# A change to a kernel

A Trainium2 kernel in raw Bass. Each change is traced through the code before it is run; then its result is given, and at the end why.

## The inputs

From the reference program:

~~~python
kernel_name = 'mk_adaln_ffn_d2_seqx_r8_7a10b1'
~~~

The reference program's inputs, by name, type and shape:

~~~text
x: float32 [128, 32, 128]
cond_8: float32 [128, 8]
L0_cond_W_base: float32 [128, 128]
L0_cond_b_base: float32 [128]
L0_cond_As: float32 [8, 16, 128]
L0_cond_Bs: float32 [8, 128, 16]
L0_ffn_weight: float32 [128, 128]
L0_ffn_gamma: float32 [128]
L0_ffn_beta: float32 [128]
L1_cond_skill_gate: float32 [8, 128, 512]
L1_cond_skill_up: float32 [8, 128, 512]
L1_cond_skill_down: float32 [8, 512, 128]
L1_cond_shared_gate: float32 [128, 512]
L1_cond_shared_up: float32 [128, 512]
L1_cond_shared_down: float32 [512, 128]
L1_ffn_w_gate: float32 [384, 128]
L1_ffn_w_up: float32 [384, 128]
L1_ffn_w_down: float32 [128, 384]
~~~

## The kernel

This version passes the check below. Parts that the changes do not touch are left out, as marked.

~~~python
from contextlib import ExitStack
import concourse.bass as bass
from concourse import mybir
F32 = mybir.dt.float32
F32R = mybir.dt.float32r
BF16 = mybir.dt.bfloat16
I32 = mybir.dt.int32
I16 = mybir.dt.int16
U16 = mybir.dt.uint16
U32 = mybir.dt.uint32
ALU = mybir.AluOpType
ACT = mybir.ActivationFunctionType
X = mybir.AxisListType.X
XY = mybir.AxisListType.XY
ADD, SUB, MUL = ALU.add, ALU.subtract, ALU.mult
T = 32
E = 8
PT = 16
NT = 30
WIDE = 6
NARROW = 14
NM = WIDE + NARROW
NSLOT = PT * NT
XR = 4
DW = 136
RM = 12582912.0
J0 = 2
WRING = 5
class Waits:
    def __init__(self, e):
        self.e, self.passed = e, {}
    def wait_ge(self, sem, n):
        if n > self.passed.get(sem.name, 0):
            self.e.wait_ge(sem, n)
            self.passed[sem.name] = n
def program(nc, x, cond, Wb, bb, As, Bs, fw, gamma, beta, sg, su, sd, hg, hu, hd, wg, wu, wd, out):
    ctx = ExitStack()
    with ctx:
        base = 16512
        off = [base]
        def at(name, shape, dt, o=None):
            n = 2 if dt in (BF16, I16, U16) else 4
            for d in shape[1:]:
                n *= d
            n = (n + 31) // 32 * 32
            if o is None:
                o = off[0]
                off[0] += n
            assert o + n <= 229344, (name, o + n)
            return nc.alloc_sbuf_tensor_at(name, shape, dt, offset=o)
        def sem(name):
            return ctx.enter_context(nc.semaphore(name))
        ps = ctx.enter_context(nc.psum_tensor("ps", [128, 4096], F32))
        bank = [ps[:, 512 * i:512 * i + 512] for i in range(8)]
        X1 = at("X1", [128, T, 128], F32)
        WT = at("WT", [128, 2, 2, 512], F32R, base)
        identF = at("identF", [128, 128], F32)
        WQ = at("WQ", [128, 9, 128], F32)
        S = at("S", [128, 192], F32)
# ... lines 60 to 64 left out
        WD = at("WD", [128, 2, E * 512], F32R)
        Wr = at("Wr", [128, 3, 2, 2, 512], F32R)
        RX = off[0]
        XT = at("XT", [128, 2, T, 128], F32R)
        C = at("C", [128, T * DW], F32)
        RH = off[0]
# ... lines 71 to 74 left out
        RQ = off[0]
# ... lines 76 to 78 left out
        RS = off[0]
        SHh = [at(f"SHh{m}", [128, 512], F32R) for m in range(2)]
        SHl = [at(f"SHl{m}", [128, 512], F32R) for m in range(2)]
        SD = at("SD", [128, 2, 512], F32R)
# ... lines 83 to 98 left out
        stg = at("stg", [128, 8, 512], F32)
# ... lines 100 to 119 left out
        ST = at("ST", [128, 2, 8], F32)
        KC = at("KC", [128, 8], F32)
        assert off[0] <= RH, off[0] - RH
        off[0] = RH
        wst = at("wst", [128, WRING, 2, 512], F32R)
        WbTh = at("WbTh", [128, 128], F32R)
        WbTl = at("WbTl", [128, 128], F32R)
        AsTh = at("AsTh", [128, 128], F32R)
        AsTl = at("AsTl", [128, 128], F32R)
        BT = at("BT", [128, 128], F32)
        w2T = at("w2T", [128, 128], F32)
        grow = at("grow", [1, 3, 128], F32)
        KS = at("KS", [128, 4, 2, 12], F32)
        RT = at("RT", [128, 8, 8], F32)
# ... lines 134 to 145 left out
        U = at("U", [128, 3, 4096], F32, R1 + 49152)
        G = at("G", [128, 3, 4096], F32, RH)
        tS = at("tS", [128, 4, 1024], F32, R1)
        U_i = at("U_i", [128, 3, 4096], I16, R1)
        UA = at("UA", [128, 12, 1024], I16, R1 + 16384)
# ... lines 151 to 154 left out
        xscr = nc.dram_tensor("xscr", (128, T * 128), F32, kind="Internal").ap()
        wscr = nc.dram_tensor("wscr", (E * 128, 2048), F32, kind="Internal").ap()
        s_cond, s_as, s_wb, s_bs = sem("s_cond"), sem("s_as"), sem("s_wb"), sem("s_bs")
        s_x = [sem(f"s_x{i}") for i in range(5)]
        s_rows, s_fw, s_wq = sem("s_rows"), sem("s_fw"), sem("s_wq")
        s_stg = [sem(f"s_stg{i}") for i in range(8)]
        s_wst = [sem(f"s_wst{i}") for i in range(WRING)]
        s_wr = [sem(f"s_wr{i}") for i in range(3)]
        s_wz, d_ov = sem("s_wz"), sem("d_ov")
        s_xs = [sem(f"s_xs{i}") for i in range(2)]
        s_xr, s_ob, s_zero = sem("s_xr"), sem("s_ob"), sem("s_zero")
        k_const, d_const = sem("k_const"), sem("d_const")
        p_xt, p_wt, p_rows, p_hid, p_z, p_var, p_rst, p_route, p_w2 = (
            sem(n) for n in ("p_xt", "p_wt", "p_rows", "p_hid", "p_z", "p_var", "p_rst", "p_route", "p_w2"))
        a_exp, a_xh, a_wt, a_rows, a_sq, a_zg, a_beta, a_whi = (
            sem(n) for n in ("a_exp", "a_xh", "a_wt", "a_rows", "a_sq", "a_zg", "a_beta", "a_whi"))
        d_xl, d_wt, d_rows, d_hid, d_var, d_xn, d_mx1 = (
            sem(n) for n in ("d_xl", "d_wt", "d_rows", "d_hid", "d_var", "d_xn", "d_mx1"))
        d_rt, d_w2, d_hot, d_absw, d_place, d_parts, d_tern, d_ord, d_et = (
            sem(n) for n in ("d_rt", "d_w2", "d_hot", "d_absw", "d_place", "d_parts", "d_tern", "d_ord", "d_et"))
        k_tab, d_tab, p_tab = sem("k_tab"), sem("d_tab"), sem("p_tab")
        k_wlo, k_rst = sem("k_wlo"), sem("k_rst")
        d_col, p_max, d_top = sem("d_col"), sem("p_max"), sem("d_top")
        d_sc = sem("d_sc")
        a_q, d_q, p_q, d_x1, p_x1t, a_xt, d_xt = (
            sem(n) for n in ("a_q", "d_q", "p_q", "d_x1", "p_x1t", "a_xt", "d_xt"))
        a_wdh, k_wdl, a_wt2 = sem("a_wdh"), sem("k_wdl"), sem("a_wt2")
        p_sg, p_su, a_sg, d_sh, a_shh, d_shl, k_shl, p_sd, a_sy, d_sy = (
# ... lines 183 to 195 left out
        QSC, XSC, XIV, XPQ = 1, 2, 3, 4
        GSC, GIV, GIX, GPQ, GPR, USC, UIV, UIX = range(5, 13)
        YSC, YIV, YIX, OUS, OUR, OSC, ORC, OIX = range(13, 21)
        RMC, ONE = S4[:, 36:37], S4[0:1, 40:41]
        A0, A1, AZ, AV, AR = (bank[0], bank[1]), bank[2], bank[3], bank[4], (bank[5], bank[7])
        BG, BU, BY, BX = (bank[0], bank[1]), (bank[2], bank[3]), (bank[4], bank[5]), (bank[6], bank[7])
        NG, NR, HK = 2 * E, 2 * E + 3, 4 * J0
        IOTA, PART, TRI0, IDENT, TRI, CTR, HALVES, MEAN, NONE, PLACES = 3, 4, 5, 6, 7, 8, 9, 10, 11, 12
        SPLITS = (0, 2, 2, 2, 2, 2, 2, 2, 2, 3, 0, 0)
        LARGEST = {10: 0, 12: 1, 14: 2, 18: 3, 22: 4, 26: 5, 30: 6, 33: 7}
        WDS = {8: (0,), 10: (1, 2), 11: (3, 4)}
        WTURN = (20, 22, 24)
        SPAN = {"": slice(0, 512), "a": slice(0, 256), "b": slice(256, 512)}
        def stored(k):
            return 16 * len(range(k, NG, WRING))
        WHY = "made from the slots' rows alone"
        def on_pool(m):
            return m < 4 or (HK <= m <= 29 and m % 2 == 0)
        def low_at(m):
            return (k_shl if on_pool(m) else d_shl), sum(on_pool(x) == on_pool(m) for x in range(m + 1))
        def c_there(j):
            return (a_ci, j + 1) if j < 3 else (k_ci, j - 2)
        def c_low_there(j):
            return (k_xcl, j // 2 - 1) if j in (5, 7) else (d_xcl, (1, 2, 3, 4, 5, 0, 6)[j])
        def cols(j):
            return slice(512 * j, 512 * j + 512)
        def wide_c(A):
            return A.rearrange("p (t b) -> p t b", t=4)
        def group(j):
            return C[:, 4 * DW * j:4 * DW * (j + 1)].rearrange("p (t b) -> p t b", t=4)[:, :, 0:128]
        def spot(r):
            return C[:, bass.ds(r, T, step=DW)]
        def place(n):
            return (n if n < HK else n + 2) % 4
        def half(q, h):
            return slice(256 * (q % 2) + 128 * h, 256 * (q % 2) + 128 * h + 128)
        TILES = [16, 17, 0, 18, 19, 1, 20, 21, 2, 22, 23, 3, 24, 25, 4, 26, 27, 5, 28, 29]
        def size(i):
            return 16 if TILES[i] < 16 else 12
        def pair(s):
            return s % 2
        def rows(A, s, b=0):
            return A[:, 2 * b:2 * b + 2, 0:T * size(s // 2)]
        def x_half(a, j):
            return XT[:, a, 4 * j:4 * j + 4, :].rearrange("p t b -> p (t b)")
        SX, IX, SU, IU, SG_, IG, SGQ, S2, I2, S3, I3, SXQ, SGR, TMP, MXC, MXG, MXU, MX2, MX3, RC = range(44, 64)
        GM, UM, G2M, OM = 66, 78, 90, 104
        def col(k):
            return S[:, k:k + 1]
        def slot(s):
            return ps[:, 1024 * s:1024 * s + 1024]
        def sloti(s):
            return slot(s).bitcast(I32)
        def pc(p):
            return slice(1024 * p, 1024 * p + 1024)
        HALF = {"": slice(0, 1024), "a": slice(0, 512), "b": slice(512, 1024)}
        ORDER = [(q, jp) for jp in range(4) for q in range(3)]
        PIECE = [4 * q + jp for q, jp in ORDER]
        POOLED = (3, 6, 9)
# ... lines 255 to 257 left out
        PE_ORDER = "u0 u1 gt gsp u2 u3 u4 u5 u6 u7 u8 u9 u10 u11 ut usp".split()
        ACT_ORDER = ("e0 e1 q0 e2 s0 e3 e4 q1 e5 s1 q2 e6 s2 e7 s3 e8 q4 e9 s4 e10 q5 e11 s5 q7 s6 q8 s7 q10 s8 A4 s9 A7 "
                     "s10 q11 A2 s11a A10 s11b A5 A1 A9 A8 A3 A6 A0 Q0 Q1 Q2 Q3 Q4 Q5 Q6 Q7 Q8 Q9 Q10 A11 Q11").split()
        DVE_ORDER = ("gtop gsc r0 r1 r2 r3 y0 m0 r5 r4 y1 r6 m1 y2 r8 r7 r9 y4 r10 r11 um y5 utop m2 usc m4 y7 m3 m5 y8 m7 "
                     "m6 m8 y10 m10 y11b y11a m9 m11a m11b").split()
        POOL_ORDER = "q6 t0 q3 t1 t2 q9 t3 t4 y3 t5 t6 t7 y6 t8 t9 t10 y9 t11a t11b v0 v1 v2 v3 v4 v5 v6 v7 v8 v9 v10 v11".split()
        OF = {0: 2, 1: 3, 2: 2, 4: 3, 5: 2, 7: 1, 8: 3, 10: 2, 11: 0}
        def nth(order, step):
            return sum(k[0] == step[0] and k[1:2].isdigit() for k in order[:order.index(step) + 1])
        def pooled_nth(step):
            return sum(k[0] == step[0] and int(k[1:]) in POOLED for k in POOL_ORDER[:POOL_ORDER.index(step) + 1] if k[1:].isdigit())
        def part(j, a_, b_):
            return ps[:, 1536 * (j % 2):1536 * (j % 2) + 1536].bitcast(I32).rearrange("p (q n) -> p q n", q=3)[:, :, 128 * a_:128 * b_]
        PARTS = [(0, 1, 2, 3, 4), (0, 2, 4)] + 6 * [(0, 4)]
        OPARTS = [sum(len(x) - 1 for x in PARTS[:j + 1]) for j in range(8)]
        def o_part(j, t):
            return (OPARTS[j - 1] if j else 0) + sum(x <= t for x in PARTS[j][:-1])
        def home(j, t):
            return bank[0 if (j, t // 2) == (7, 1) else 6 + j % 2]
        block = ctx.enter_context(nc.Block())
        @block.tensor
        def _(e):
            w = Waits(e)
            def turn(o_, i_):
                return e.transpose(o_, i_, identF[:, :])
            def mm(o_, l, r, start=True, stop=True):
                return e.matmul(o_, l, r, start=start, stop=stop, skip_group_check=True)
            def busy(k, B, w_, x_):
                for _ in range(k):
                    mm(B, w_, x_)
            def turn_max(k, B, src):
                w.wait_ge(d_col, k + 1)
                turn(B[0:1, 0:128], src).then_inc(p_max, 1)
            def spread_max(k, B):
                w.wait_ge(d_top, k + 1)
                mm(B[:, 128:129], ONE.broadcast_to([1, 128]), S4[0:1, 41 + k:42 + k]).then_inc(p_max, 1)
# ... lines 294 to 297 left out
            turn(bank[6][:, 384:512], w2r[:, :]).then_inc(p_w2, 1)
            def hidden(i):
                b = i % 3
                w.wait_ge(a_xh, i + 1)
                w.wait_ge(d_wt, 1)
                if i >= 1:
                    w.wait_ge(d_hid, i)
                mm(A1, AsTh[:, :], xTh[:, b, :], True, False)
                mm(A1, AsTl[:, :], xTh[:, b, :], False, False)
                w.wait_ge(d_xl, i + 1)
                mm(A1, AsTh[:, :], xTl[:, b, :], False, True).then_inc(p_hid, 1)
            def turns(i):
                w.wait_ge(s_x[0 if i == 0 else (i + 2) // 2], 16)
                if i >= 2:
                    w.wait_ge(d_xl, i - 1)
                for t in range(4):
                    last = turn(A0[i % 2][:, 128 * t:128 * t + 128], X1[:, 4 * i + t, :])
                last.then_inc(p_xt, 1)
            for n in range(12):
# ... lines 317 to 331 left out
                if n == 2:
                    hidden(1)
                    w.wait_ge(s_bs, 16)
                    mm(AV[:, 0:128], bsr[:, :], ctr[:, :]).then_inc(p_rows, 1)
                    w.wait_ge(d_rows, 2)
                    w.wait_ge(a_wt, 2)
# ... lines 338 to 355 left out
                if n == 1:
                    w.wait_ge(d_hot, 1)
                    w.wait_ge(k_const, TRI)
                    mm(bank[6][:, 0:8], tri[:, :], S[:, 64:72])
                    mm(bank[6][:, 8:16], ones[:, :], S[:, 64:72]).then_inc(p_route, 1)
                if n == 4:
                    w.wait_ge(d_absw, 1)
                    mm(bank[6][:, 16:17], ones[:, :], S[:, 10:11]).then_inc(p_route, 1)
                if n == 6:
                    w.wait_ge(d_place, 2)
                    mm(bank[6][0:1, 0:NSLOT], bcF[:, :], Pm[:, :]).then_inc(p_route, 1)
                if n == 8:
                    w.wait_ge(d_parts, 2)
                    w.wait_ge(d_ord, 1)
                    mm(bank[6][:, 18:20], ones[:, :], S[:, 46:48])
                    turn(bank[6][:, 384:512], tpos[:, :]).then_inc(p_route, 1)
                if n > 2 and n - 1 < 8:
                    hidden(n - 1)
                i = n - 2
                if 0 <= i < 8:
# ... lines 376 to 378 left out
                    if i >= 1:
                        w.wait_ge(d_var, i)
                    for t in range(4):
                        last = mm(AV[:, t:t + 1], sq[:, i % 2, 128 * t:128 * t + 128], KC[:, 4:5])
                    last.then_inc(p_var, 1)
                i = n - 3
                if 0 <= i < 8:
                    w.wait_ge(k_rst, i + 1)
                    w.wait_ge(d_rows, 3)
                    if i >= 2:
                        w.wait_ge(d_xn, i - 1)
                    for t in range(4):
                        B = A0[1] if i == 7 and t >= 2 else AR[i % 2]
# ... lines 392 to 400 left out
            w.wait_ge(d_tab, 1)
            w.wait_ge(d_var, 8)
            mm(bank[4][0:1, 0:NSLOT], ones[:, 0:1], tmpQ[:, :]).then_inc(p_tab, 1)
            w.wait_ge(k_tab, 3)
            mm(bank[3][:, 0:NSLOT], ones[:, :], tmpP[:, :], True, False)
            mm(bank[3][:, 0:NSLOT], ones[:, :], iof[:, :], False, True).then_inc(p_tab, 1)
            def shared_up(n):
                j, q, b = n // 4, n % 4, n % 2
                ws = slice(128 * q, 128 * q + 128)
                w.wait_ge(d_xt, j + 1)
                w.wait_ge(k_wlo, NR)
                if n >= 2:
                    w.wait_ge(a_sg, n - 1)
# ... lines 414 to 423 left out
            def shared_down(m):
                j, q = m // 4, m % 4
                k = 0 if j < J0 else j % 2
                ws = slice(128 * q, 128 * q + 128)
                w.wait_ge(*low_at(m))
                if q == 0 and j == 1:
                    w.wait_ge(a_sy, 1)
                if q == 0 and j >= 4:
                    w.wait_ge(d_sy, j - 3)
                mm(BY[k], SD[:, 0, ws], Hh[:, m % 4, :], q == 0, False)
                mm(BY[k], SD[:, 1, ws], Hh[:, m % 4, :], False, False)
                mm(BY[k], SD[:, 0, ws], Hl[:, m % 4, :], False, q == 3).then_inc(p_sd, 1)
# ... lines 436 to 472 left out
            def down(s):
                i, h = divmod(s, 2)
                n = T * size(i)
                Z = BY[i % 2][:, 0:n]
# ... lines 477 to 614 left out
        def _(e):
            w = Waits(e)
            def cp(o_, i_):
                return e.tensor_copy(o_, i_)
            def tt(o_, a, b, op):
                return e.tensor_tensor(o_, a, b, op)
            def ts(o_, a, s1, s2, op0, op1=ALU.bypass):
                return e.tensor_scalar(o_, a, s1, s2, op0, op1)
            def stt(o_, a, s, b, op0, op1):
                return e.scalar_tensor_tensor(out=o_, in0=a, scalar=s, in1=b, op0=op0, op1=op1)
            def red(o_, i_, op, absv=False):
                return e.tensor_reduce(o_, i_, X, op, apply_absolute_value=absv)
            def low(o_, a, hi):
                return tt(o_, a, hi.bitcast(F32), SUB)
            def top(k, B):
                w.wait_ge(p_max, 2 * k + 1)
                red(S4[0:1, 41 + k:42 + k], B[0:1, 0:128], ALU.max).then_inc(d_top, 1)
            routed = 0
            def step(ins):
                nonlocal routed
                ins.then_inc(d_rt, 1)
                routed += 1
                return routed
# ... lines 638 to 641 left out
            ts(w2r[:, :].rearrange("b (e r) -> b e r", e=E),
               S[:, 0:8].rearrange("b (e a) -> b e a", a=1).broadcast_to([128, E, 16]), 2.0, None, MUL).then_inc(d_w2, 1)
            w.wait_ge(p_w2, 1)
            cp(w2T[:, :], bank[6][:, 384:512]).then_inc(d_w2, 1)
# ... lines 646 to 653 left out
            def narrow(i):
                b = i % 3
                w.wait_ge(a_xh, i + 1)
                if i >= 3:
                    w.wait_ge(p_z, i - 2)
                low(xTl[:, b, :], A0[i % 2], xTh[:, b, :]).then_inc(d_xl, 1)
            def hidden(i):
                w.wait_ge(p_hid, i + 1)
                w.wait_ge(d_w2, 2)
                if i >= 2:
                    w.wait_ge(p_z, i - 1)
                tt(hs[:, i % 2, :].rearrange("p (t b) -> p t b", t=4), A1.rearrange("p (t b) -> p t b", t=4),
                   w2T[:, :].rearrange("p (a b) -> p a b", a=1).broadcast_to([128, 4, 128]), MUL).then_inc(d_hid, 1)
            for n in range(12):
                if n < 8:
                    narrow(n)
                if n == 0:
# ... lines 671 to 684 left out
                    w.wait_ge(d_rt, n_)
                    n_ = step(ts(S[:, 36:38], S[:, 34:36], 1.0 - 1.0 / 12, None, MUL))
                    w.wait_ge(d_rt, n_hot)
                    tt(S[:, 64:72], S[:, 48:56], S[:, 56:64], ADD).then_inc(d_hot, 1)
                    w.wait_ge(d_rt, n_)
                    step(stt(S[:, 38:40], S[:, 34:36], 1.0 / 12, S[:, 36:38], MUL, ADD))
                if n == 1:
                    w.wait_ge(a_wt, 2)
                    low(WbTl[:, :], bank[5][:, 0:128], WbTh[:, :]).then_inc(d_wt, 1)
                    hidden(0)
                    w.wait_ge(p_rows, 1)
                    cp(S[:, 8:10], AZ[:, 0:2]).then_inc(d_rows, 1)
                    cp(S[:, 143:144], AZ[:, 2:3]).then_inc(d_rows, 1)
                if n == 2:
                    hidden(1)
                    w.wait_ge(a_rows, 2)
                    w.wait_ge(d_rows, 1)
                    tt(KC[:, 6:7], KC[:, 5:6], S[:, 8:9], MUL).then_inc(d_rows, 1)
                    w.wait_ge(p_route, 1)
                    step(cp(S[:, 72:80], bank[6][:, 0:8]))
                    n_all = step(cp(S[:, 80:88], bank[6][:, 8:16]))
# ... lines 706 to 716 left out
                if n == 3:
# ... lines 718 to 721 left out
                    n_a = step(tt(KS[:, 0, 0, 4:12], S[:, 88:96], KS[:, 0, 1, 4:12], SUB))
                    hidden(2)
                    n_ = n_a
                    for k in range(3):
# ... lines 726 to 728 left out
                KA, KB = KS[:, 3, 0, 4:12], KS[:, 3, 1, 4:12]
                def after(*counts):
                    w.wait_ge(d_rt, max(counts))
                if n == 4:
# ... lines 733 to 735 left out
                    n_3 = step(tt(RT[:, 2, :], KB, KS[:, 0, 1, 4:12], SUB))
                    hidden(3)
                    n_4 = step(tt(etC[:, 0:16, :], iof[0:1, 0:16].rearrange("p (t a) -> p t a", a=1).broadcast_to([1, 16, 7]),
                                  KS[0:1, 3, 0, 4:11].rearrange("p (a e) -> p a e", a=1).broadcast_to([1, 16, 7]), ALU.is_ge))
                    n_5 = step(ts(iot[:, 0:NT], iof[0:1, 0:NT], -1.0, float(NT - 1), MUL, ADD))
                    n_6 = step(stt(etF[:, NT:NT + 1], KS[0:1, 3, 0, 11:12], float(NARROW - WIDE), KS[0:1, 3, 1, 11:12], ADD, ALU.max))
                    n_7 = step(ts(etB[:, WIDE:16], iof[0:1, WIDE:16], KS[0:1, 3, 0, 11:12], None, ALU.is_lt))
                    after(n_4)
                    n_4 = step(red(etA[:, 0:16], etC[:, 0:16, :], ADD))
                if n in (5, 6, 7, 8):
                    if n == 5:
                        w.wait_ge(k_const, PART)
                        cp(bcF[:, :], bcI[:, :]).then_inc(d_place, 1)
                        w.wait_ge(d_rt, n_tmp)
                        stt(Pm[:, :], iof[:, :], S[:, 43:44], tmpP[:, :], ALU.is_equal, ADD).then_inc(d_place, 1)
                        w.wait_ge(p_route, 2)
                        n_ = step(ts(S[:, 44:45], bank[6][:, 16:17], 0.7 / 16384, None, MUL))
                    if n == 6:
                        w.wait_ge(d_rt, n_)
                        n_7 = step(tt(tsc[:, :], tpos[:, :], tneg[:, :], ADD))
                        step(tt(tpos[:, :], tpos[:, :], tneg[:, :], SUB))
                        w.wait_ge(d_rt, n_7)
                        red(S[:, 46:47], tsc[:, :], ADD).then_inc(d_parts, 1)
                    if n == 7:
                        w.wait_ge(p_route, 3)
                        cp(ordI[:, :], bank[6][0:1, 0:NSLOT]).then_inc(d_ord, 1)
                    hidden(n - 1)
                if n == 9:
                    w.wait_ge(p_route, 4)
                    n_ = step(ts(S[:, 140:141], bank[6][:, 18:19], 1.0, None, ALU.max))
                    cp(tern[:, :], bank[6][:, 384:512]).then_inc(d_tern, 1)
                    w.wait_ge(d_rt, n_)
                    n_ = step(e.reciprocal(S[:, 141:142], S[:, 140:141]))
                i = n - 4
                if 0 <= i < 8:
                    for h in "ab" if i == 7 else ("",):
                        w.wait_ge(a_beta, i + 1 + (h == "b"))
                        m = 183 if h == "b" else 184 + i
                        red(S[:, m:m + 1], xnT[:, cols(i)][:, SPAN[h]], ALU.max, True).then_inc(d_mx1, 1)
                if n == 4:
                    after(n_1, n_2, n_3)
                    n_1 = step(ts(RT[:, 3, :], RT[:, 0, :], 12.0, -28.0, ALU.is_ge, MUL))
                    n_2 = step(ts(RT[:, 4, :], RT[:, 0, :], 24.0, -28.0, ALU.is_ge, MUL))
                    n_3 = step(tt(RT[:, 5, :], KA, RT[:, 2, :], ADD))
                    n_8 = step(stt(RT[:, 6, :], RT[:, 1, :], 16.0, S[:, 72:80], MUL, ADD))
                    after(n_1, n_2)
# ... lines 782 to 808 left out
                if n == 5:
                    w.wait_ge(d_rt, n_)
                    n_6 = step(ts(S[:, 45:46], S[:, 44:45], -1.0, None, MUL))
                    step(ts(tpos[:, :], fwr[:, :], S[:, 44:45], None, ALU.is_gt))
                    w.wait_ge(d_rt, n_6)
                    n_ = step(ts(tneg[:, :], fwr[:, :], S[:, 45:46], None, ALU.is_lt))
                if n == 6:
                    w.wait_ge(d_parts, 1)
                    n_ = step(tt(tsc[:, :], tpos[:, :], fwr[:, :], MUL))
                    w.wait_ge(d_rt, n_)
                    red(S[:, 47:48], tsc[:, :], ADD).then_inc(d_parts, 1)
                if n == 9:
                    w.wait_ge(d_rt, n_)
                    n_alpha = step(tt(S[:, 142:143], S[:, 141:142], bank[6][:, 19:20], MUL))
                i = n - 2
                if 0 <= i < 8:
                    w.wait_ge(p_var, i + 1)
                    if i >= 2:
                        w.wait_ge(k_rst, i - 1)
                    ts(ST[:, i % 2, 0:4], AV[:, 0:4], 1.0, 1e-5, MUL, ADD).then_inc(d_var, 1)
                i = n - 3
                if 0 <= i < 8:
                    for h in "ab" if i == 7 else ("",):
                        w.wait_ge(p_rst, i + 1 + (h == "b"))
                        w.wait_ge(a_zg, i + 1)
                        tt(xnT[:, cols(i)][:, SPAN[h]], (A0[1] if h == "b" else AR[i % 2])[:, SPAN[h]], xnT[:, cols(i)][:, SPAN[h]], MUL).then_inc(d_xn, 1)
                if n == 4:
                    after(n_tmp)
                    n_tmp = step(ts(tmpP[:, :], iof[:, :], S[:, 42:43], None, ALU.is_equal))
                    after(n_et)
                    step(ts(etI[:, 0, 0:NT + 1], etF[:, 0:NT + 1], 512.0, None, MUL))
                    ts(etI[:, 1, 0:NT], etF[:, 0:NT], 128.0, None, MUL).then_inc(d_et, 1)
            w.wait_ge(d_mx1, 9)
            red(S[:, 180:181], S[:, 183:192], ALU.max).then_inc(d_col, 1)
# ... lines 843 to 851 left out
            def shared_hidden(n):
                w.wait_ge(p_su, n + 1)
                w.wait_ge(a_sg, n + 1)
                if 4 <= n < HK:
                    w.wait_ge(*low_at(n - 4))
                if n >= HK + 4:
                    w.wait_ge(*low_at(n - 4))
                tt(HbS[:, place(n), :], Gb[:, n % 2, :], BU[n % 2], MUL).then_inc(d_sh, 1)
            def shared_low(m):
                w.wait_ge(a_shh, m + 1)
                low(Hl[:, m % 4, :], HbS[:, place(m), :], Hh[:, m % 4, :]).then_inc(d_shl, 1)
            for j in range(12):
                if j < 8:
                    w.wait_ge(a_q, j + 1)
                    ts(qT[:, cols(j)], xnT[:, cols(j)], RM, None, SUB).then_inc(d_q, 1)
                if 1 <= j < 9:
                    xj = X1w[:, cols(j - 1)]
# ... lines 869 to 881 left out
                if 0 <= n < HK:
                    if n == 0:
                        for k in range(WRING):
                            w.wait_ge(s_wst[k], stored(k))
                    shared_hidden(n)
                if 1 <= n <= HK and not on_pool(n - 1):
# ... lines 888 to 890 left out
            def hidden_of(s):
                w.wait_ge(p_eu, s + 1)
                if s:
                    w.wait_ge(d_ehl, s)
                w.wait_ge(a_eg, s + 1)
                tt(rows(HbS, s), rows(Gb, s), ps[:, 1024:2048].rearrange("p (u n) -> p u n", u=2)[:, :, 0:T * size(s // 2)], MUL).then_inc(d_eh, 1)
            def low_of(s):
                w.wait_ge(a_ehh, s + 1)
                low(rows(Hl, s, pair(s)), rows(HbS, s), rows(Hh, s, pair(s))).then_inc(d_ehl, 1)
            def places(i, h):
                n = size(i) - 8 if h else 8
                t = PT * TILES[i] + 8 * h
                w.wait_ge(d_tab, 3)
                return nc.values_load_multi_w_load_instructions(
                    colI[0:1, t:t + n], engines=(mybir.EngineType.DVE,), min_val=0, max_val=DW - 1, skip_runtime_bounds_check_because=WHY)[1]
            def scatter(i, h, at_):
                n = size(i) // 2
                t = PT * TILES[i] + n * h
                w.wait_ge(p_ed, 2 * i + 2)
                w.wait_ge(s_zero, 16)
                w.wait_ge(a_sy, J0)
                if i or h:
                    w.wait_ge(d_ey, 2 * i + h)
                for s in range(n):
                    c = spot(at_[n * h + s])
                    last = stt(c, BY[i % 2][:, T * (n * h + s):T * (n * h + s) + T], Wt[:, t + s:t + s + 1], c, MUL, ADD)
                last.then_inc(d_ey, 1)
            Sb = S4[:, 0:36]
            w9 = WQ[:, :, :].rearrange("p k (q i) -> p (k q) i", i=32)
            def wide(c):
                return c.rearrange("p (q a) -> p q a", a=1).broadcast_to([128, 36, 32])
# ... lines 922 to 1015 left out
            e.reciprocal(col(IX), col(SX)).then_inc(d_sc, 1)
            ts(col(SXQ), col(SX), 1.0 / 32767, None, MUL).then_inc(d_sc, 1)
            def c_low(j):
                w.wait_ge(*c_there(j))
                w.wait_ge(k_xch, j + 1)
                low(XCl[:, cols(j)], C_i[:, cols(j)], XCh[:, cols(j)]).then_inc(d_xcl, 1)
            def largest(k, D, m, there):
                p = PIECE[k]
                w.wait_ge(there, k + 1)
                return red(S[:, m + p:m + p + 1], D[:, pc(p)], ALU.max, True)
            def scale(sc, iv, mx, k):
                w.wait_ge(d_sc, XPQ)
                ts(col(sc), mx, col(SXQ), 1e-12, MUL, ALU.max).then_inc(d_sc, 1)
                w.wait_ge(d_sc, k)
                e.reciprocal(col(iv), col(sc)).then_inc(d_sc, 1)
                w.wait_ge(d_sc, k + 1)
                tt(col(iv), col(iv), col(SX), MUL).then_inc(d_sc, 1)
# ... lines 1033 to 1045 left out
            for step_ in DVE_ORDER:
# ... lines 1047 to 1049 left out
                elif step_ == "gsc":
                    w.wait_ge(p_max, 6)
                    scale(SG_, IG, bank[7][:, 128:129], GSC)
                    ts(col(SGQ), col(SG_), 1.0 / 65536, None, MUL).then_inc(d_sc, 1)
                    w.wait_ge(d_sc, GPQ)
                    ts(col(SGR), col(SGQ), 1.0 / 32767, None, MUL).then_inc(d_sc, 1)
                elif step_ == "um":
                    w.wait_ge(d_mxu, 12)
# ... lines 1058 to 1091 left out
            w.wait_ge(d_sc, OUS)
            ts(col(SGR), col(I3), 1.0 / 32767, None, MUL).then_inc(d_sc, 1)
            for p in range(12):
                w.wait_ge(a_yq, p + 1)
# ... lines 1096 to 1128 left out
        def _(e):
            w = Waits(e)
            def do(o_, i_, func=ACT.Copy, **kw):
                return e.activation(o_, i_, func, **kw)
            e.dma_start(S[:, 0:8], cond).then_inc(s_cond, 16)
            e.dma_start(asr[:, :], As.rearrange("e r c -> (e r) c")).then_inc(s_as, 16)
            e.dma_start(wbr[:, :], Wb).then_inc(s_wb, 16)
            e.dma_start(bsr[:, :].rearrange("o (e r) -> o e r", e=E), Bs.rearrange("e o r -> o e r")).then_inc(s_bs, 16)
            w.wait_ge(d_const, 2)
            do(S[0:1, 15:16], ONE, ACT.Exp)
            w.wait_ge(d_rt, 1)
            do(S[:, 16:24], S[:, 0:8], ACT.Exp, bias=S[:, 12:13], scale=1.0, accum_out=S[:, 13:14]).then_inc(a_exp, 1)
            split = 0
            def down_high(k):
                w.wait_ge(s_stg[k], 64 if k < 3 else 48)
                do(WD[:, 0, cols(k)], wdr[:, k, :]).then_inc(a_wdh, 1)
            for n in range(12):
                if n < 8:
                    w.wait_ge(p_xt, n + 1)
                    if n >= 3:
                        w.wait_ge(p_z, n - 2)
# ... lines 1150 to 1161 left out
                if n == 2:
                    w.wait_ge(p_rows, 2)
                    do(BT[:, :], AV[:, 0:128]).then_inc(a_rows, 1)
                    w.wait_ge(p_rows, 3)
                    do(KC[:, 5:6], AR[0][:, 128:129]).then_inc(a_rows, 1)
                i = n - 2
                if 0 <= i < 8:
                    w.wait_ge(p_z, i + 1)
                    if i >= 2:
                        w.wait_ge(p_var, i - 1)
                    w.wait_ge(a_rows, 2)
                    do(sq[:, i % 2, :], AZ, ACT.Square, bias=KC[:, 5:6]).then_inc(a_sq, 1)
                    w.wait_ge(d_rows, 3)
                    do(xnT[:, cols(i)], AZ, ACT.Identity, scale=S[:, 8:9], bias=KC[:, 6:7]).then_inc(a_zg, 1)
                for _ in range(SPLITS[n]):
                    b = split % 8
                    w.wait_ge(s_stg[b], 16 * (split // 8 + 1))
                    if WRING <= split < NG:
                        w.wait_ge(s_wst[split % WRING], 16 * (split // WRING))
                    hi = wst[:, split % WRING, 0, :] if split < NG else SHh[split - NG][:, :] if split < NR - 1 else SD[:, 0, :]
                    do(hi, stg[:, b, :]).then_inc(a_whi, 1)
                    split += 1
                for k in WDS.get(n, ()):
                    down_high(k)
            do(S[:, 11:12], S[:, 13:14], ACT.Gelu_apprx_tanh)
            def shared_gelu(n):
                w.wait_ge(p_sg, n + 1)
                if n >= 2:
                    w.wait_ge(d_sh, n - 1)
                do(Gb[:, n % 2, :], BG[n % 2], ACT.Gelu_apprx_tanh).then_inc(a_sg, 1)
            def shared_high(m):
                w.wait_ge(d_sh, m + 1)
                if 4 <= m < HK or m >= HK + 4:
                    w.wait_ge(p_sd, m - 3)
                do(Hh[:, m % 4, :], HbS[:, place(m), :]).then_inc(a_shh, 1)
            def shared_sum(m):
                w.wait_ge(p_sd, m + 1)
                w.wait_ge(s_zero, 16)
                do(group(m // 4), wide_c(BY[0])).then_inc(a_sy, 1)
            def round_xn(j):
                w.wait_ge(d_sc, QSC)
                do(xnT[:, cols(j)], xnT[:, cols(j)], ACT.Identity, scale=S[:, 183:184], bias=RMC).then_inc(a_q, 1)
            round_xn(0)
            round_xn(1)
            for j in range(12):
                if j < 6:
                    round_xn(j + 2)
                if 1 <= j < 9:
                    i = j - 1
                    w.wait_ge(p_x1t, i + 1)
                    w.wait_ge(k_wlo, NR)
                    do(x_half(0, i), bank[5 + i % 3]).then_inc(a_xt, 1)
                    if 3 <= i < 6:
                        down_high(2 + i)
                n = j - 2
                if n == 0:
                    for k in range(WRING):
                        w.wait_ge(s_wst[k], stored(k))
                if 0 <= n < HK:
                    shared_gelu(n)
# ... lines 1222 to 1227 left out
            def gelu_of(s):
                w.wait_ge(p_eg, s + 1)
                w.wait_ge(*((d_eh, s) if s else (d_sh, HK)))
                do(rows(Gb, s), ps[:, 0:1024].rearrange("p (u n) -> p u n", u=2)[:, :, 0:T * size(s // 2)], ACT.Gelu_apprx_tanh).then_inc(a_eg, 1)
            def high_of(s):
                w.wait_ge(d_eh, s + 1)
                w.wait_ge(*((p_ed, s - 1) if s >= 2 else (p_sd, 2 * s + 6)))
                do(rows(Hh, s, pair(s)), rows(HbS, s)).then_inc(a_ehh, 1)
            def down_weights(i):
                at_ = nc.values_load_multi_w_load_instructions(
                    etI[0:1, 0, TILES[i]:TILES[i] + 1], engines=(mybir.EngineType.Activation,), min_val=0, max_val=7 * 512,
                    skip_runtime_bounds_check_because=WHY)[1][0]
                if i < 2:
                    w.wait_ge(p_x1t, 4 * i + 4)
                    w.wait_ge(s_xs[i], 64)
                    w.wait_ge(a_wdh, E)
                    w.wait_ge(k_wdl, E)
                else:
                    w.wait_ge(p_ed, 2 * i - 2)
                do(WT[:, i % 2, :, :], WD[:, :, bass.ds(at_, 512)]).then_inc(a_wt2, 1)
# ... lines 1248 to 1338 left out
        def _(e):
            w = Waits(e)
            def ts(o_, a, s1, s2, op0=MUL, op1=ADD):
                return e.tensor_scalar(o_, a, s1, s2, op0, op1)
            def low(o_, a, hi):
                return e.tensor_tensor(o_, a, hi.bitcast(F32), SUB)
            e.memset(identF[:, :], 0.0).then_inc(k_const, 1)
            e.memset(ones[:, :], 1.0).then_inc(k_const, 1)
# ... lines 1347 to 1359 left out
            e.iota(vint[:, :], pattern=[[0, 2 * NT + 1], [1, 8]], base=128, channel_multiplier=0).then_inc(k_const, 1)
            split = 0
            for n in range(12):
                i = n - 2
                if 0 <= i < 8:
                    w.wait_ge(d_var, i + 1)
                    w.wait_ge(k_const, HALVES)
                    if i >= 2:
                        w.wait_ge(p_rst, i - 1)
                    e.tensor_tensor(ST[:, i % 2, 4:8], ST[:, i % 2, 0:4], KC[:, 0:4], ALU.pow).then_inc(k_rst, 1)
                if n == 9:
                    w.wait_ge(k_const, PLACES)
# ... lines 1372 to 1374 left out
                    w.wait_ge(d_et, 1)
                    w.wait_ge(k_tab, 2)
                    ts(iof[:, :], iof[:, :], S[:, 43:44], S[:, 39:40], ALU.is_equal, MUL).then_inc(k_tab, 1)
                for _ in range(SPLITS[n]):
                    hi, lo = ((wst[:, split % WRING, 0, :], wst[:, split % WRING, 1, :]) if split < NG else
                              (SHh[split - NG][:, :], SHl[split - NG][:, :]) if split < NR - 1 else (SD[:, 0, :], SD[:, 1, :]))
                    w.wait_ge(a_whi, split + 1)
                    low(lo, stg[:, split % 8, :], hi).then_inc(k_wlo, 1)
                    split += 1
            def down_low(k):
                w.wait_ge(a_wdh, k + 1)
                low(WD[:, 1, cols(k)], wdr[:, k, :], WD[:, 0, cols(k)]).then_inc(k_wdl, 1)
            w.wait_ge(d_tab, 3)
            w.wait_ge(p_tab, 2)
            e.memset(C[:, 0:8 * DW], 0.0).then_inc(k_zero, 1)
            def shared_low(m):
                w.wait_ge(a_shh, m + 1)
                low(Hl[:, m % 4, :], HbS[:, place(m), :], Hh[:, m % 4, :]).then_inc(k_shl, 1)
# ... lines 1393 to 1433 left out
            for n_, step in enumerate(POOL_ORDER):
                kind, h = step[0], step[-1] if step[-1] in "ab" else ""
                p = int(step[1:].rstrip("ab"))
                c = HALF[h]
                k = POOLED.index(p) if p in POOLED else None
                if kind == "q":
                    w.wait_ge(d_sc, GIX)
# ... lines 1441 to 1468 left out
        def _(e):
            w = Waits(e)
            def input_part(k):
                a_, b_ = ((0, 4), (4, 8), (8, 16), (16, 24), (24, 32))[k]
                e.dma_start(X1[:, a_:b_, :], x[:, a_:b_, :]).then_inc(s_x[k], 16)
# ... lines 1474 to 1477 left out
            def staged(n):
                if n < NG:
                    e.dma_start(stg[:, n % 8, :], (sg, su)[n % 2][n // 2]).then_inc(s_stg[n % 8], 16)
                elif n < NR - 1:
                    e.dma_start(stg[:, n % 8, :], (hg, hu)[n - NG]).then_inc(s_stg[n % 8], 16)
                else:
                    e.dma_start(stg[:, n % 8, :].rearrange("p (c h) -> p c h", c=4),
                                hd.rearrange("(c p) h -> p c h", p=128)).then_inc(s_stg[n % 8], 16)
            e.dma_start(fwr[:, :], fw).then_inc(s_fw, 16)
            w.wait_ge(s_bs, 16)
# ... lines 1488 to 1491 left out
            for n in range(NR):
                w.wait_ge(k_wlo, n + 1)
                if n < NG:
                    e.dma_start(wscr[128 * (n // 2):128 * (n // 2) + 128, 1024 * (n % 2):1024 * (n % 2) + 1024],
                                wst[:, n % WRING, :, :].bitcast(F32).rearrange("p a h -> p (a h)")).then_inc(s_wst[n % WRING], 16)
                if n + 8 < NR:
                    staged(n + 8)
                for k in {11: (0,), 12: (1,), 13: (2,), 14: (3,), 15: (4, 5, 6, 7)}.get(n, ()):
                    e.dma_start(wdr[:, k, :].rearrange("p (c h) -> p c h", c=4),
                                sd[k].rearrange("(c p) h -> p c h", p=128)).then_inc(s_stg[k], 16)
                if n == 9:
                    e.dma_start(WQ[:, 0:3, :], wu.rearrange("(k p) h -> p k h", p=128)).then_inc(s_wq, 16)
                    e.dma_start(WQ[:, 3:6, :], wg.rearrange("(k p) h -> p k h", p=128)).then_inc(s_wq, 16)
                    e.dma_start(WQ[:, 6:9, :], wd.rearrange("p (k i) -> p k i", k=3)).then_inc(s_wq, 16)
            def load_tile(i, done):
                w.wait_ge(d_et, 1)
                row = e.value_load(etI[0:1, 1, TILES[i]:TILES[i] + 1], min_val=0, max_val=7 * 128)
                for k in range(WRING):
                    w.wait_ge(s_wst[k], stored(k))
                if i in (0, 1):
                    w.wait_ge(k_wdl, 4 * i + 4)
                if i >= 3:
                    w.wait_ge(p_eu, 2 * i - 4)
                e.dma_start(Wr[:, i % 3, :, :, :].bitcast(F32).rearrange("p m a h -> p (m a h)"),
                            wscr[bass.ds(row, 128), :]).then_inc(done, 16)
# ... lines 1517 to 1545 left out
_INS = ['x', 'cond_8', 'L0_cond_W_base', 'L0_cond_b_base', 'L0_cond_As', 'L0_cond_Bs', 'L0_ffn_weight', 'L0_ffn_gamma',
        'L0_ffn_beta', 'L1_cond_skill_gate', 'L1_cond_skill_up', 'L1_cond_skill_down', 'L1_cond_shared_gate',
        'L1_cond_shared_up', 'L1_cond_shared_down', 'L1_ffn_w_gate', 'L1_ffn_w_up', 'L1_ffn_w_down']
def kernel(**inputs):
# ... lines 1550 to 1555 left out
    for name in _INS:
        a = _np.ascontiguousarray(inputs[name])
        arrays[f"in_{name}_dram"] = a
        args.append(nc.dram_tensor(f"in_{name}_dram", a.shape, _mybir.dt.from_np(a.dtype), kind="ExternalInput").ap())
    args.append(nc.dram_tensor("out_0_dram", (128, 32, 128), _mybir.dt.float32, kind="ExternalOutput").ap())
# ... lines 1561 to 1564 left out
~~~

## The check

Each version is built for the chip and then run in the instruction-level simulator with its race detector on. The run must end, and the outputs must be finite and agree with the reference within bounds. A version can fail by a data race, a semaphore race, a deadlock, NaN or inf, wrong values, a read of memory that it has not written, or a refusal by the build. The simulator fills memory that was never written with NaN and refuses most reads of bytes that still belong to an earlier tile.

## Change 1, to the kernel above

~~~diff
--- before.py
+++ after.py
@@ -159,6 +159,7 @@
         s_rows, s_fw, s_wq = sem("s_rows"), sem("s_fw"), sem("s_wq")
         s_stg = [sem(f"s_stg{i}") for i in range(8)]
         s_wst = [sem(f"s_wst{i}") for i in range(WRING)]
+        s_wd = [sem(f"s_wd{i}") for i in range(E)]
         s_wr = [sem(f"s_wr{i}") for i in range(3)]
         s_wz, d_ov = sem("s_wz"), sem("d_ov")
         s_xs = [sem(f"s_xs{i}") for i in range(2)]
@@ -173,7 +174,7 @@
         d_rt, d_w2, d_hot, d_absw, d_place, d_parts, d_tern, d_ord, d_et = (
             sem(n) for n in ("d_rt", "d_w2", "d_hot", "d_absw", "d_place", "d_parts", "d_tern", "d_ord", "d_et"))
         k_tab, d_tab, p_tab = sem("k_tab"), sem("d_tab"), sem("p_tab")
-        k_wlo, k_rst = sem("k_wlo"), sem("k_rst")
+        k_whi, k_wlo, k_rst = sem("k_whi"), sem("k_wlo"), sem("k_rst")
         d_col, p_max, d_top = sem("d_col"), sem("p_max"), sem("d_top")
         d_sc = sem("d_sc")
         a_q, d_q, p_q, d_x1, p_x1t, a_xt, d_xt = (
@@ -201,9 +202,10 @@
         BG, BU, BY, BX = (bank[0], bank[1]), (bank[2], bank[3]), (bank[4], bank[5]), (bank[6], bank[7])
         NG, NR, HK = 2 * E, 2 * E + 3, 4 * J0
         IOTA, PART, TRI0, IDENT, TRI, CTR, HALVES, MEAN, NONE, PLACES = 3, 4, 5, 6, 7, 8, 9, 10, 11, 12
-        SPLITS = (0, 2, 2, 2, 2, 2, 2, 2, 2, 3, 0, 0)
+        SPLITS = (0, 2, 2, 1, 2, 1, 2, 1, 2, 2, 2, 2)
+        NP = sum(SPLITS[:9])
         LARGEST = {10: 0, 12: 1, 14: 2, 18: 3, 22: 4, 26: 5, 30: 6, 33: 7}
-        WDS = {8: (0,), 10: (1, 2), 11: (3, 4)}
+        WDS = {1: (2,), 2: (3,), 3: (4, 5), 4: (6,), 5: (7,)}
         WTURN = (20, 22, 24)
         SPAN = {"": slice(0, 512), "a": slice(0, 256), "b": slice(256, 512)}
         def stored(k):
@@ -744,12 +746,13 @@
                     n_4 = step(red(etA[:, 0:16], etC[:, 0:16, :], ADD))
                 if n in (5, 6, 7, 8):
                     if n == 5:
+                        hidden(4)
+                        w.wait_ge(p_route, 2)
+                        n_ = step(ts(S[:, 44:45], bank[6][:, 16:17], 0.7 / 16384, None, MUL))
                         w.wait_ge(k_const, PART)
                         cp(bcF[:, :], bcI[:, :]).then_inc(d_place, 1)
                         w.wait_ge(d_rt, n_tmp)
                         stt(Pm[:, :], iof[:, :], S[:, 43:44], tmpP[:, :], ALU.is_equal, ADD).then_inc(d_place, 1)
-                        w.wait_ge(p_route, 2)
-                        n_ = step(ts(S[:, 44:45], bank[6][:, 16:17], 0.7 / 16384, None, MUL))
                     if n == 6:
                         w.wait_ge(d_rt, n_)
                         n_7 = step(tt(tsc[:, :], tpos[:, :], tneg[:, :], ADD))
@@ -759,7 +762,8 @@
                     if n == 7:
                         w.wait_ge(p_route, 3)
                         cp(ordI[:, :], bank[6][0:1, 0:NSLOT]).then_inc(d_ord, 1)
-                    hidden(n - 1)
+                    if n > 5:
+                        hidden(n - 1)
                 if n == 9:
                     w.wait_ge(p_route, 4)
                     n_ = step(ts(S[:, 140:141], bank[6][:, 18:19], 1.0, None, ALU.max))
@@ -772,6 +776,12 @@
                         w.wait_ge(a_beta, i + 1 + (h == "b"))
                         m = 183 if h == "b" else 184 + i
                         red(S[:, m:m + 1], xnT[:, cols(i)][:, SPAN[h]], ALU.max, True).then_inc(d_mx1, 1)
+                i = n - 2
+                if 0 <= i < 8:
+                    w.wait_ge(p_var, i + 1)
+                    if i >= 2:
+                        w.wait_ge(k_rst, i - 1)
+                    ts(ST[:, i % 2, 0:4], AV[:, 0:4], 1.0, 1e-5, MUL, ADD).then_inc(d_var, 1)
                 if n == 4:
                     after(n_1, n_2, n_3)
                     n_1 = step(ts(RT[:, 3, :], RT[:, 0, :], 12.0, -28.0, ALU.is_ge, MUL))
@@ -820,12 +830,6 @@
                 if n == 9:
                     w.wait_ge(d_rt, n_)
                     n_alpha = step(tt(S[:, 142:143], S[:, 141:142], bank[6][:, 19:20], MUL))
-                i = n - 2
-                if 0 <= i < 8:
-                    w.wait_ge(p_var, i + 1)
-                    if i >= 2:
-                        w.wait_ge(k_rst, i - 1)
-                    ts(ST[:, i % 2, 0:4], AV[:, 0:4], 1.0, 1e-5, MUL, ADD).then_inc(d_var, 1)
                 i = n - 3
                 if 0 <= i < 8:
                     for h in "ab" if i == 7 else ("",):
@@ -1138,9 +1142,9 @@
             do(S[0:1, 15:16], ONE, ACT.Exp)
             w.wait_ge(d_rt, 1)
             do(S[:, 16:24], S[:, 0:8], ACT.Exp, bias=S[:, 12:13], scale=1.0, accum_out=S[:, 13:14]).then_inc(a_exp, 1)
-            split = 0
+            split = NP
             def down_high(k):
-                w.wait_ge(s_stg[k], 64 if k < 3 else 48)
+                w.wait_ge(s_wd[k], 16)
                 do(WD[:, 0, cols(k)], wdr[:, k, :]).then_inc(a_wdh, 1)
             for n in range(12):
                 if n < 8:
@@ -1173,7 +1177,7 @@
                     do(sq[:, i % 2, :], AZ, ACT.Square, bias=KC[:, 5:6]).then_inc(a_sq, 1)
                     w.wait_ge(d_rows, 3)
                     do(xnT[:, cols(i)], AZ, ACT.Identity, scale=S[:, 8:9], bias=KC[:, 6:7]).then_inc(a_zg, 1)
-                for _ in range(SPLITS[n]):
+                for _ in range(SPLITS[n] if n >= 9 else 0):
                     b = split % 8
                     w.wait_ge(s_stg[b], 16 * (split // 8 + 1))
                     if WRING <= split < NG:
@@ -1181,9 +1185,9 @@
                     hi = wst[:, split % WRING, 0, :] if split < NG else SHh[split - NG][:, :] if split < NR - 1 else SD[:, 0, :]
                     do(hi, stg[:, b, :]).then_inc(a_whi, 1)
                     split += 1
-                for k in WDS.get(n, ()):
-                    down_high(k)
             do(S[:, 11:12], S[:, 13:14], ACT.Gelu_apprx_tanh)
+            for k in range(2):
+                down_high(k)
             def shared_gelu(n):
                 w.wait_ge(p_sg, n + 1)
                 if n >= 2:
@@ -1211,8 +1215,8 @@
                     w.wait_ge(p_x1t, i + 1)
                     w.wait_ge(k_wlo, NR)
                     do(x_half(0, i), bank[5 + i % 3]).then_inc(a_xt, 1)
-                    if 3 <= i < 6:
-                        down_high(2 + i)
+                    for k in WDS.get(i, ()):
+                        down_high(k)
                 n = j - 2
                 if n == 0:
                     for k in range(WRING):
@@ -1378,7 +1382,14 @@
                 for _ in range(SPLITS[n]):
                     hi, lo = ((wst[:, split % WRING, 0, :], wst[:, split % WRING, 1, :]) if split < NG else
                               (SHh[split - NG][:, :], SHl[split - NG][:, :]) if split < NR - 1 else (SD[:, 0, :], SD[:, 1, :]))
-                    w.wait_ge(a_whi, split + 1)
+                    if split < NP:
+                        w.wait_ge(s_stg[split % 8], 16 * (split // 8 + 1))
+                        if split >= WRING:
+                            w.wait_ge(s_wst[split % WRING], 16 * (split // WRING))
+                        e.tensor_copy(hi, stg[:, split % 8, :]).then_inc(k_whi, 1)
+                        w.wait_ge(k_whi, split + 1)
+                    else:
+                        w.wait_ge(a_whi, split + 1 - NP)
                     low(lo, stg[:, split % 8, :], hi).then_inc(k_wlo, 1)
                     split += 1
             def down_low(k):
@@ -1498,7 +1509,7 @@
                     staged(n + 8)
                 for k in {11: (0,), 12: (1,), 13: (2,), 14: (3,), 15: (4, 5, 6, 7)}.get(n, ()):
                     e.dma_start(wdr[:, k, :].rearrange("p (c h) -> p c h", c=4),
-                                sd[k].rearrange("(c p) h -> p c h", p=128)).then_inc(s_stg[k], 16)
+                                sd[k].rearrange("(c p) h -> p c h", p=128)).then_inc(s_wd[k], 16)
                 if n == 9:
                     e.dma_start(WQ[:, 0:3, :], wu.rearrange("(k p) h -> p k h", p=128)).then_inc(s_wq, 16)
                     e.dma_start(WQ[:, 3:6, :], wg.rearrange("(k p) h -> p k h", p=128)).then_inc(s_wq, 16)
~~~

### Trace

1. The hunks, in order.
 - New semaphores `s_wd[0..7]` and `k_whi`.
 - `SPLITS` is redistributed, `NP = sum(SPLITS[:9])` is new, and `WDS` is now keyed by the X1 tile index.
 - Vector, n == 5: `hidden(4)` and the S[:, 44:45] read of bank 6 move ahead of the two `d_place` instructions. For n = 6, 7, 8 `hidden(n - 1)` stays.
 - Vector: the `d_var` block (AV, which is bank 4, into ST) moves ahead of the later routing blocks.
 - Scalar: `split` starts at NP, splits run only for n >= 9, and `down_high` waits on `s_wd[k]` and is issued later.
 - GpSimd: splits below NP get a `tensor_copy` for the high half.
 - Sync: the `wdr` loads increment `s_wd[k]`.

2. Counts. NG = 16 and NR = 19. The old SPLITS sums to 8*2+3 = 19. The new one is 2+2+1+2+1+2+1+2 = 13 through n = 8, then 2+2+2, again 19. So NP = 13. GpSimd makes high halves 0..12 and Scalar makes 13..18. `a_whi` ends at 6, and the GpSimd wait `split + 1 - NP` runs 1..6. They agree.

3. Does each GpSimd copy see its staged data? Split 0 waits `s_stg[0] >= 16`, split 8 waits `s_stg[0] >= 32`, and split 12 waits `s_stg[4] >= 32`. Sync issues `staged(n + 8)` after `k_wlo >= n + 1`, so slot 0's second load follows split 0's low half. No two loads of one slot are in flight on one semaphore. Overwriting stg slot 0 needs both its readers finished: the low half waits `k_whi >= 1`, hence the copy has completed, and `k_wlo` is on the low half itself.

4. Does the copy overwrite a `wst` slot still being stored? Split 5 waits `s_wst[0] >= 16` (store 0). Split 10 waits 32 (stores 0 and 5). Split 12, slot 2, also waits 32 (stores 2 and 7). Each store increments by 16 after `k_wlo >= n + 1`. The missing `< NG` bound is harmless because splits below 13 are below 16.

5. Read after write on GpSimd: `low` reads `hi` just after the copy. The Trainium skill's GPSIMD page says consecutive Pool instructions are not a barrier between cores. The explicit `w.wait_ge(k_whi, split + 1)` settles it. The operands are SBUF only, so the engine is legal. F32 into F32R is a form this engine already writes through `low(lo, ...)`. If its rounding differed from Scalar's, `lo` would still be computed from the stored `hi`.

6. Handover to Scalar at split 13: slot 3 waits `s_stg[5] >= 32` and `s_wst[3] >= 32`. Store 8 follows `k_wlo >= 9`, so GpSimd's write of split 8 is ordered before Scalar's through that DMA. Split 15, slot 0, waits 48, which is stores 0, 5, 10. Splits 16, 17, 18 wait `s_stg[0..2] >= 48` and write SHh and SD. Split 15's store 10 needs `k_wlo >= 11`, reached at GpSimd n = 7, before any GpSimd wait on `a_whi`. There is no cycle.

7. The `wdr` loads. The old thresholds 64 and 48 were three or two stage loads plus one. Now one load each gives 16 on its own semaphore. `down_high` order is 0, 1, then 2 (i=1), 3 (i=2), 4 and 5 (i=3), 6 (i=4), 7 (i=5). This is increasing, so `a_wdh >= k + 1` still names the right k. Loads 0 and 1 come after `k_wlo` 12 and 13, both made by GpSimd at n = 8 without Scalar's `a_whi`, so Scalar's waits after its loop are met. Load 2 needs `k_wlo >= 14`, fed by Scalar's n = 9. Loads 4..7 need 16.

8. Can later `down_high` calls stall GpSimd or Sync in a ring? Indices 5, 6, 7 remain at i = 3, 4, 5. Only 0..4 moved, and 4 is done by i = 3. `load_tile(0)` waits `k_wdl >= 4`, which needs `down_high(3)`, done at i = 2. Scalar up to i = 3 waits, among others, on `p_x1t`, `k_wlo`, early `p_sg`; its `p_sd` waits start at m = 4. The GpSimd order in the omitted part (lines 1393 to 1433) and the rest of Sync are not printed. From the printed lines, `wdr` is reused no earlier than `load_tile` 0 and 1, guarded by `k_wdl` 4 and 8.

9. Vector n == 5. `hidden(4)` waits `p_hid >= 5`, `d_w2 >= 2` and `p_z >= 3`. TensorE's `hidden(4)` is at its n = 5 and needs `d_hid >= 4` and `d_xl >= 5`, both from Vector n <= 4. `d_place` is needed by TensorE only at n == 6. So moving `hidden(4)` ahead makes no ring. The `d_rt` sequence is unchanged since the moved step passes only `d_place` and `d_hid` increments. TensorE's n == 6 write of bank 6 waits `d_place >= 2`, which now comes after the read of bank6[:, 16:17] in the FIFO Vector queue. So this wait now covers that read.

10. The `d_var` move. At Vector n it waits `p_var >= n - 1`, produced at TensorE's n. What does TensorE's n need first?
 - n = 2: `d_rows` 2 from Vector n = 1.
 - n = 6: `d_place` 2 from Vector n = 5.
 - n = 8: `d_parts` 2 (Vector n = 6) and `d_ord` 1 (n = 7).
 - n = 4: `d_absw` 1, whose producer is on an omitted line. Lines 782 to 808 follow the moved block, and if the producer stood there for n = 4 a ring would form. The printed lines do not show that.

11. Remaining `d_var` terms: `k_rst >= i - 1` comes from GpSimd two trips earlier, whose splits wait only on DMA and its own semaphores for n <= 8. AV's next write waits `d_var >= i`, after the read. ST's rewrite keeps its `k_rst` wait.

12. Did anyone rely on `d_var` covering the blocks that now follow it? GpSimd's n = 9 work changes `iof`, whose Vector reads are at n = 0, 4 and 5, covered by `d_var` 8 issued at n = 9. After the loop TensorE writes bank 4 on `d_var >= 8`, after the AV read. Vector's bank6[:, 19:20] read at n == 9 now follows `d_var` 8, but the printed TensorE writes that come next go to banks 4 and 3. The later X1 transposes depend on later Vector work.

13. Earlier GpSimd progress is no longer tied to Scalar's `a_whi` for splits 0..12, but `k_wlo >= NR` still passes through `a_whi` 6 at Scalar n = 11, later than the old n = 9. So `x_half` and `shared_up`, which wait on it, are no less protected. Semaphores grow by nine. The total cannot be formed from the print, and the visible names leave room.

14. Weighing: no fault is shown. The riskiest new access is the GpSimd read of `hi` right after its own copy, closed by `w.wait_ge(k_whi, split + 1)`. The residual risk is a ring through the unseen `d_absw` producer or the omitted GpSimd order. The forecast is a pass.

Verdict before the run: it passes the check (chance of passing: 82 in 100).

### Result

The version passed the check.

## Why change 1 passed

A near version failed with a semaphore race:

~~~text
SemaphoreRace: SP (I-8775) increments semaphore 114:s_stg2 from 48 to 64 and is not ordered after Activation (I-5672)'s wait for it >= 48, which can be met by SP (I-8766) (incremented it to 48) and also by this update: on hardware the wait may pass after either.
~~~

From that version to this one:

~~~diff
--- before.py
+++ after.py
@@ -160,4 +160,5 @@
         s_stg = [sem(f"s_stg{i}") for i in range(8)]
         s_wst = [sem(f"s_wst{i}") for i in range(WRING)]
+        s_wd = [sem(f"s_wd{i}") for i in range(E)]
         s_wr = [sem(f"s_wr{i}") for i in range(3)]
         s_wz, d_ov = sem("s_wz"), sem("d_ov")
@@ -1144,5 +1145,5 @@
             split = NP
             def down_high(k):
-                w.wait_ge(s_stg[k], 64 if k < 3 else 48)
+                w.wait_ge(s_wd[k], 16)
                 do(WD[:, 0, cols(k)], wdr[:, k, :]).then_inc(a_wdh, 1)
             for n in range(12):
@@ -1509,5 +1510,5 @@
                 for k in {11: (0,), 12: (1,), 13: (2,), 14: (3,), 15: (4, 5, 6, 7)}.get(n, ()):
                     e.dma_start(wdr[:, k, :].rearrange("p (c h) -> p c h", c=4),
-                                sd[k].rearrange("(c p) h -> p c h", p=128)).then_inc(s_stg[k], 16)
+                                sd[k].rearrange("(c p) h -> p c h", p=128)).then_inc(s_wd[k], 16)
                 if n == 9:
                     e.dma_start(WQ[:, 0:3, :], wu.rearrange("(k p) h -> p k h", p=128)).then_inc(s_wq, 16)
~~~

The easiest place to break was the staging semaphore. `staged(n)` gives `s_stg[2]` three loads (n = 2, 10, 18), so it reaches 48. Scalar waits for that 48 at split 18, which the new `SPLITS` puts at n = 11.

In the near version the `wdr` load for k = 2 also incremented `s_stg[2]`, taking it from 48 to 64. Sync issues it after `k_wlo` >= 14, hence after split 13 only, while `staged(18)` goes out after `k_wlo` >= 11. Nothing makes the k = 2 load wait for Scalar's split 18 or for the completion of `staged(18)`. The message names s_stg2, 48 to 64 and the wait for 48; I-8766 is likely `staged(18)` and I-8775 likely the `wdr` load.

The rule is in the message, and the Trainium skill's DMA page agrees: two DMAs in flight on one semaphore let a wait pass on mixed completions.

Now `.then_inc(s_wd[k], 16)` and `w.wait_ge(s_wd[k], 16)` give each `wdr` load its own semaphore, with one increment of 16. `s_stg` then counts stage loads only.

The shared semaphore also stands in the first kernel, which passed. Its printed lines show no order between that load and split 18's wait either. There the wait came at n = 9, after `down_high(0)`'s wait for `s_stg[0]` to reach 64 at n = 8. The simulator pass does not establish chip behaviour.

The trace in hindsight. The forecast was right. Step 3 checked that loads of one slot do not overlap on one semaphore, and step 7 saw that each `wdr` load now has its own. Together they hold the deciding fact, but neither says that sharing would let split 18's wait for 48 be met by the k = 2 load. Step 14 instead names the GpSimd read of `hi` as the riskiest access. That read is guarded, but it is not what the near version broke.

Steps 8 and 10 rested on left-out lines. The result settles for the simulator that the unseen `d_absw` producer and the omitted GpSimd order form no deadlock.

To carry over. When a change delays waits on a semaphore that a second family of DMAs also increments, check that no wait can be met by a later increment in place of one that it counts, for example because each later increment is ordered after every earlier threshold's wait or after the increments which that wait counts, or because the families use separate semaphores.
